# A change to a kernel

A Trainium2 kernel in raw Bass. Each change is traced through the code before it is run; then its result is given, and at the end why.

## The inputs

From the reference program:

~~~python
kernel_name = 'mk_hybrid_d2_jaxref_r8_ca6d5e'
~~~

The reference program's inputs, by name, type and shape:

~~~text
L0_attn_a_X: float32 [16, 256, 128]
L0_attn_a_W_q: float32 [128, 256]
L0_attn_a_W_k: float32 [128, 256]
L0_attn_a_W_v: float32 [128, 256]
L0_attn_a_W_o: float32 [256, 128]
L0_attn_a_lambda_q1: float32 [8, 16]
L0_attn_a_lambda_k1: float32 [8, 16]
L0_attn_a_lambda_q2: float32 [8, 16]
L0_attn_a_lambda_k2: float32 [8, 16]
L0_attn_a_rms_scale: float32 [32]
L0_attn_b_Wq: float32 [128, 128]
L0_attn_b_Wk: float32 [128, 128]
L0_attn_b_Wv: float32 [128, 128]
L0_attn_b_Wo: float32 [128, 128]
L0_ffn_gate_w: float32 [128, 8]
L0_ffn_gate_b: float32 [8]
L0_ffn_sh_w1: float32 [128, 512]
L0_ffn_sh_b1: float32 [512]
L0_ffn_sh_w2: float32 [512, 128]
L0_ffn_sh_b2: float32 [128]
L0_ffn_ew1: float32 [8, 128, 512]
L0_ffn_eb1: float32 [8, 512]
L0_ffn_ew2: float32 [8, 512, 128]
L0_ffn_eb2: float32 [8, 128]
L1_attn_a_Wq: float32 [128, 128]
L1_attn_a_bq: float32 [128]
L1_attn_a_Wk: float32 [128, 128]
L1_attn_a_bk: float32 [128]
L1_attn_a_Wv: float32 [128, 128]
L1_attn_a_bv: float32 [128]
L1_attn_b_gamma1: float32 [128]
L1_attn_b_W_in: float32 [384, 128]
L1_attn_b_conv_w: float32 [192, 1, 4]
L1_attn_b_conv_b: float32 [192]
L1_attn_b_W_gates: float32 [384, 192]
L1_attn_b_b_gates: float32 [384]
L1_attn_b_forget_base: float32 [192]
L1_attn_b_W_out: float32 [128, 192]
L1_attn_b_gamma2: float32 [128]
L1_attn_b_W_grow: float32 [512, 128]
L1_attn_b_W_shrink: float32 [128, 256]
L1_ffn_norm1_w: float32 [128]
L1_ffn_norm2_w: float32 [128]
L1_ffn_wq: float32 [128, 128]
L1_ffn_wk: float32 [128, 128]
L1_ffn_wv: float32 [128, 128]
L1_ffn_wo: float32 [128, 128]
L1_ffn_router_w: float32 [128, 8]
L1_ffn_sh_gate: float32 [128, 256]
L1_ffn_sh_up: float32 [128, 256]
L1_ffn_sh_down: float32 [256, 128]
L1_ffn_e_gate: float32 [8, 128, 256]
L1_ffn_e_up: float32 [8, 128, 256]
L1_ffn_e_down: float32 [8, 256, 128]
~~~

## The kernel

This version passes the check below. Parts that the changes do not touch are left out, as marked.

~~~python
from contextlib import ExitStack
import concourse.bass as bass
from concourse import mybir
F32 = mybir.dt.float32
F32R = mybir.dt.float32r
BF16 = mybir.dt.bfloat16
I32 = mybir.dt.int32
U32 = mybir.dt.uint32
ALU = mybir.AluOpType
ACT = mybir.ActivationFunctionType
AX = mybir.AxisListType.X
P = 128
D = 128
SEQ = 256
NSEQ = 16
TPS = SEQ // P
BLK = 512
TPB = BLK // P
NBLK = NSEQ * SEQ // BLK
# ... lines 20 to 29 left out
EARLY = NBLK - 2
# ... lines 31 to 34 left out
        self.eng, self.sem, self.base, self.n = eng, sem, base, 0
# ... lines 36 to 39 left out
class Stage:
    closed = []
    def __init__(self, nc):
        self.nc, self.ctx, self.sems = nc, ExitStack(), []
    def sb(self, name, shape, dt=F32):
        return self.ctx.enter_context(self.nc.sbuf_tensor(name, shape, dt))
    def bank(self, name, banks=1):
        return self.ctx.enter_context(self.nc.psum_tensor(name, [P, 512 * banks], F32))
    def sem(self, name):
        s = self.nc.alloc_semaphore(name)
        self.sems.append(s)
        return s
# ... lines 52 to 59 left out
def sparse_constants(nc, ctx, G):
    C = {}
    C["before"] = ctx.enter_context(nc.sbuf_tensor("before", [P, P], BF16))
    C["ones"] = ctx.enter_context(nc.sbuf_tensor("ones", [P, P], BF16))
    C["ids"] = ctx.enter_context(nc.sbuf_tensor("ids", [P, 2, NTT], F32))
    C["rank"] = ctx.enter_context(nc.sbuf_tensor("rank", [P, E], F32))
    C["eidx"] = ctx.enter_context(nc.sbuf_tensor("eidx", [P, E], F32))
    C["ebase"] = ctx.enter_context(nc.sbuf_tensor("ebase", [P, E], F32))
    C["thr"] = ctx.enter_context(nc.sbuf_tensor("thr", [P, CAP // TILE], F32))
    C["kidx"] = ctx.enter_context(nc.sbuf_tensor("kidx", [P, NTAB], F32))
    C["krow"] = ctx.enter_context(nc.sbuf_tensor("krow", [P, NTAB], F32))
    C["slot"] = ctx.enter_context(nc.sbuf_tensor("slot", [P, TILE // P], F32))
    C["e_one"] = ctx.enter_context(nc.sbuf_tensor("e_one", [P, E], F32))
    G["mean"] = ctx.enter_context(nc.sbuf_tensor("mean", [P, NT], F32))
    G["rs"] = ctx.enter_context(nc.sbuf_tensor("rs", [P, NT], F32))
    G["xs"] = [ctx.enter_context(nc.sbuf_tensor(f"xs{c}", [P, NTT, ROWW], F32)) for c in range(2)]
    G["gelu"] = {n: ctx.enter_context(nc.sbuf_tensor(f"gelu_{n}", [P] + s, F32))
                 for n, s in dict(gw=[E], gb=[E], b2=[D], bs1=[4], be1=[E, 4], ws1=[512], ws2=[4, D]).items()}
    G["swiglu"] = {n: ctx.enter_context(nc.sbuf_tensor(f"swiglu_{n}", [P] + s, F32))
                   for n, s in dict(gw=[E], nw=[1], ws1=[512], ws2=[2, D]).items()}
# ... lines 80 to 85 stand in the diff
    G["Mrun"] = ctx.enter_context(nc.sbuf_tensor("Mrun", [P, E], BF16))
    G["spread"] = {n: ctx.enter_context(nc.sbuf_tensor(f"spread_{n}", [P, k], F32R)) for n, k in (("one", 528), ("q", 512), ("k", 512))}
    G["rows_zero"] = nc.alloc_semaphore("rows_zero")
    G["XBUF"] = nc.dram_tensor("xbuf", (E * CAP, ROWW), F32, kind="Internal").ap()
    G["YBUF"] = nc.dram_tensor("ybuf", (2 * NTOK, D), F32, kind="Internal").ap()
class Router:
    def __init__(self, nc, st, tag, G, kind, tiles):
        self.G, self.gelu, self.T, self.K = G, kind == "gelu", tiles, G[kind]
        sb, sem = (lambda n, s, d=F32: st.sb(f"{tag}_{n}", s, d)), (lambda n: st.sem(f"{tag}_{n}"))
# ... lines 95 to 108 left out
    def read_logits(self, dve, n, lp):
        if self.gelu:
            dve.tensor_tensor(self.lg[:, :, :], self.seen(lp), self.per_expert(self.K["gb"][:, :]), ALU.add).then_inc(self.route_step, 1)
# ... lines 112 to 178 left out
def sparse_expert_stage(nc, tag, kind, G, w):
    X, ident, C, XBUF, YBUF = G["X"], G["ident"], G["C"], G["XBUF"], G["YBUF"]
    gelu = kind == "gelu"
    SRC = X if gelu else G["Y"]
    CH = 4 if gelu else 2
# ... lines 184 to 193 left out
    sb, sem = (lambda n, s, d=F32: st.sb(f"{tag}_{n}", s, d)), (lambda n: st.sem(f"{tag}_{n}"))
    spare = sb("spare", [P, 1])
    mean, rs = G["mean"], G["rs"]
    xs, K = G["xs"], G[kind]
    gw, ws1, ws2 = K["gw"], K["ws1"], K["ws2"]
# ... lines 199 to 202 left out
    xT = [sb(f"xT{k}", [P, BLK]) for k in range(3)]
    xL = [sb(f"xL{k}", [P, BLK]) for k in range(NBLK - EARLY)]
# ... lines 205 to 211 stand in the diff
    remk, rowk, expk = [sb(n, [P, NTAB]) for n in ("remk", "rowk", "expk")]
    inv = sb("inv", [P, NTAB, HT])
    tab = sb("tab", [P, 2, NTAB], I32)
    xr = [sb(f"xr{k}", [P, HT, ROWW]) for k in range(RING)]
    g = [sb(f"g{k}", [P, CH, TILE]) for k in range(2)]
    idx = [sb(f"idx{k}", [P, HT], U32) for k in range(NI)]
    yo = [sb(f"yo{k}", [P, HT, D]) for k in range(RING)]
    if gelu:
        gb, b2, bs1, be1 = K["gb"], K["b2"], K["bs1"], K["be1"]
        b1 = [a[:, 512:516] for a in wt]
        eb2 = [a[:, 516:644] for a in wt]
    else:
        nw = K["nw"]
        ss = sb("ss", [P, 2, BLK])
        s = [sb(f"s{k}", [P, 512]) for k in range(2)]
    hb = [st.bank(f"{tag}_hb{k}") for k in range(4)]
    outb, xtb, misc, posb = [st.bank(f"{tag}_{n}") for n in ("out", "xt", "misc", "pos")]
    sh_out, turn_bank = [outb, posb], [xtb, posb, misc, xtb]
# ... lines 230 to 238 stand in the diff
    xn_ready, copy_ready = sem("xn_ready"), sem("copy_ready")
    xT_psum, xT_ready, lg_psum, pos_psum = [sem(n) for n in ("xT_psum", "xT_ready", "lg_psum", "pos_psum")]
    sh_h_psum, sh_s_ready, sh_g_ready, sh_psum, sh_added = [sem(n) for n in ("sh_h_psum", "sh_s_ready", "sh_g_ready", "sh_psum", "sh_added")]
    tab_step, tab_ready, ex_ready, fx_ready, w_step = [sem(n) for n in ("tab_step", "tab_ready", "ex_ready", "fx_ready", "w_step")]
# ... lines 243 to 245 left out
    NCONST = G["consts"]
# ... lines 247 to 254 left out
    with st.block() as block:
        @block.sync
        def _(sp):
# ... lines 258 to 277 left out
            for q in range(4):
                if q == 0:
                    for r in range(RING):
                        sp.wait_ge(back[r], NBACK * ((NTILE + RING - 1 - r) // RING))
                    sp.wait_ge(sh_added, EARLY)
# ... lines 283 to 313 left out
        def _(act):
            act.wait_ge(consts_in, NCONST)
            def turned(b):
                k = TURNS.index(b)
                act.wait_ge(xT_psum, k + 1)
# ... lines 319 to 340 stand in the diff
            act.wait_ge(route.dst_ready, 1)
            act.activation(l2[:, :, :], l2[:, :, :], ACT.Exp)
# ... lines 343 to 346 left out
            def tile_turned(k, q):
                act.wait_ge(t_psum, k + 1)
                act.activation(xT[q][:, 0:TILE], xtb[:, 0:TILE], ACT.Identity, scale=1.0 if gelu else nw[:, :]).then_inc(t_ready, 1)
            def hidden(k, q, r):
# ... lines 351 to 358 left out
                else:
# ... lines 360 to 362 left out
                    act.activation(s[q][:, 0:2 * TILE], hb[2 * q][:, 0:2 * TILE], ACT.Silu).then_inc(s_ready, 1)
# ... lines 364 to 371 left out
            for q in range(4):
                act.wait_ge(returned[q], 32)
                for t in range(q * 8, (q + 1) * 8):
                    last = act.activation(xs[1][:, t, 0:D], xs[1][:, t, 0:D], ACT.Identity, scale=W1_[:, t:t + 1])
                last.then_inc(scaled, 1)
        @block.vector
        def _(dve):
            def norm_late():
# ... lines 380 to 383 left out
                    else:
                        last = dve.tensor_scalar(xs[0][:, t, 0:D], src[:, PAD + t, :], rs[:, PAD + t:PAD + t + 1], None, ALU.mult)
# ... lines 386 to 393 stand in the diff
            def base_rows(b):
                dve.tensor_tensor(XB[:, b + 1, :, :], XB[:, b + 1, :, :], xs[0][:, b * TPB:(b + 1) * TPB, 0:D], ALU.add).then_inc(base_added, 1)
            def base_bias(b):
                dve.wait_ge(base_added, 2 * b + 1)
                dve.tensor_tensor(XB[:, b + 1, :, :], XB[:, b + 1, :, :], b2[:, :].unsqueeze(1).to_broadcast([P, TPB, D]), ALU.add).then_inc(base_added, 1)
            def add_result(b):
                dve.wait_ge(sh_psum, b + 1)
                if gelu:
# ... lines 402 to 416 stand in the diff
            route.first_gaps(dve, 0, l2[:, LATE.start:NTT, :])
            route.first_ranks(dve, 0)
# ... lines 419 to 427 left out
            dve.memset(spare[:, :], 0.0).then_inc(route.route_step, 1)
# ... lines 429 to 431 left out
            dve.tensor_copy(nE[:, :], tot).then_inc(tab_step, 1)
# ... lines 433 to 441 left out
            dve.wait_ge(tab_step, 1)
# ... lines 443 to 462 left out
            dve.memset(spare[:, :], 0.0).then_inc(tab_ready, 1)
# ... lines 464 to 523 left out
            if gelu:
                ch(dve.scalar_tensor_tensor(den[:, :], S[:, :], 1e-9, e2[:, :], ALU.mult, ALU.add))
                shared_part(EARLY)
            else:
                ch(dve.reciprocal(den[:, :], S[:, :]))
                dve.scalar_tensor_tensor(d2[:, :], e2[:, :], 1.0, den[:, :], ALU.subtract, ALU.mult).then_inc(fx_ready, 1)
                shared_part(EARLY)
                dve.wait_ge(ex_ready, 2)
                ch(dve.tensor_copy(den[:, :], e2[:, :]))
            numbers(0)
            ch(dve.tensor_scalar(S[:, :], den[:, :], 1.0, None, ALU.add))
# ... lines 535 to 541 stand in the diff
                if k > 0:
                    result(k - 1)
# ... lines 544 to 548 left out
            if not gelu:
                for b in range(EARLY, NBLK):
                    shared_hidden(b)
            ch = Chain(dve, w_step, W_STEPS)
            for q in range(4):
                dve.wait_ge(returned[q], 32)
                if q == 3:
                    dve.wait_ge(sh_added, NBLK)
# ... lines 557 to 566 left out
        def _(pe):
            def turn(b):
                k = TURNS.index(b)
                if b == EARLY:
                    pe.wait_ge(xn_ready, 1)
                if k > 2:
                    pe.wait_ge(xT_ready, k)
                bank = turn_bank[min(k, 3)]
                for t in range(TPB):
                    last = pe.transpose(bank[:, t * P:(t + 1) * P], xs[0][:, b * TPB + t, 0:D], ident[:, :])
                last.then_inc(xT_psum, 1)
            def logits():
                pe.wait_ge(xT_ready, 3)
                for n in range(NBLK - EARLY):
                    for t in range(TPB):
                        k = n * TPB + t
                        last = pe.matmul(misc[:, k * E:(k + 1) * E], xL[n][:, t * P:(t + 1) * P], gw[:, :], start=True, stop=True)
                last.then_inc(lg_psum, 1)
# ... lines 585 to 595 stand in the diff
                for t in range(NL):
                    pe.matmul(tot, C["ones"][:, :], route.Mb[:, t, :], start=t == 0, stop=False)
                pe.matmul(tot, C["ones"][:, :], G["Mrun"][:, :], start=False, stop=True).then_inc(pos_psum, 1)
            def shared_second(n):
                if n == NBLK - 1:
# ... lines 601 to 627 stand in the diff
            shared_second(EARLY - 2)
            shared_second(EARLY - 1)
            def tile_turn(k):
# ... lines 631 to 634 left out
                for h in range(HT):
                    last = pe.transpose(xtb[:, h * P:(h + 1) * P], xr[r][:, h, 0:D], ident[:, :])
# ... lines 637 to 645 left out
            def tile_second(k):
                q = k % 2
                e = pe.value_load(tab[0:1, 1, bass.ds(k, 1)], min_val=0, max_val=E - 1)
                pe.wait_ge(g_ready, k + 1)
# ... lines 650 to 661 stand in the diff
                if k + 1 < NTILE:
                    tile_turn(k + 1)
# ... lines 664 to 667 left out
            for b in range(EARLY, NBLK):
                shared_first(b)
            for b in range(EARLY, NBLK):
                shared_second(b)
    st.close()
def make_globals(nc, ctx):
    G = {}
    G["X"] = ctx.enter_context(nc.sbuf_tensor("X", [P, NT, D], F32))
    G["ident"] = ctx.enter_context(nc.sbuf_tensor("ident", [P, P], F32))
# ... lines 677 to 680 left out
def load_constants(sp, G, wg, ws):
    gelu, swiglu, consts_in = G["gelu"], G["swiglu"], G["consts_in"]
    sp.dma_start(gelu["gw"][:, :], wg["gate_w"]).then_inc(consts_in, 16)
    sp.dma_start(gelu["gb"][:, :], wg["gate_b"].rearrange("(a e) -> a e", a=1).to_broadcast([P, E])).then_inc(consts_in, 16)
    sp.dma_start(gelu["b2"][:, :], wg["sh_b2"].rearrange("(a d) -> a d", a=1).to_broadcast([P, D])).then_inc(consts_in, 16)
    sp.dma_start(gelu["bs1"][:, :], wg["sh_b1"].rearrange("(c p) -> p c", p=P), allow_slow_non_contiguous=True).then_inc(consts_in, 16)
    sp.dma_start(gelu["be1"][:, :, :], wg["eb1"].rearrange("e (c p) -> p e c", p=P), allow_slow_non_contiguous=True).then_inc(consts_in, 16)
    sp.dma_start(gelu["ws1"][:, :], wg["sh_w1"]).then_inc(consts_in, 16)
    sp.dma_start(gelu["ws2"][:, :, :], wg["sh_w2"].rearrange("(c p) d -> p c d", p=P)).then_inc(consts_in, 16)
    sp.dma_start(swiglu["gw"][:, :], ws["gate_w"]).then_inc(consts_in, 16)
    sp.dma_start(swiglu["nw"][:, :], ws["norm_w"].rearrange("(p a) -> p a", a=1)).then_inc(consts_in, 16)
    sp.dma_start(swiglu["ws1"][:, 0:256], ws["sh_gate"]).then_inc(consts_in, 16)
    sp.dma_start(swiglu["ws1"][:, 256:512], ws["sh_up"]).then_inc(consts_in, 16)
    sp.dma_start(swiglu["ws2"][:, :, :], ws["sh_down"].rearrange("(c p) d -> p c d", p=P)).then_inc(consts_in, 16)
def init_globals(nc, G, x):
# ... lines 696 to 699 left out
    X, ident, C = G["X"], G["ident"], G["C"]
# ... lines 701 to 754 left out
def attention_stage(nc, tag, kind, G, w):
    X, Y, ident = G["X"], G.get("Y"), G["ident"]
    diff, full, masked = kind == "diff", kind == "full", kind != "full"
    NMAP, QUAD, NQ = 16, 4, 4
# ... lines 759 to 762 left out
    VW = NV * DV
# ... lines 764 to 768 left out
    SCALE = float(DH) ** -0.5
    XS = X[:, :, :].rearrange("p (s t) d -> p s t d", t=TPS)
    YS = Y[:, :, :].rearrange("p (s t) d -> p s t d", t=TPS) if full else None
# ... lines 772 to 778 stand in the diff
    half, epsr = sb("half", [P, 32]), sb("epsr", [P, TPS])
    nil, inv_dv, eps_dv = sb("nil", [P, TPS]), sb("inv_dv", [P, 16]), sb("eps_dv", [P, 16])
    xn = sb("xn", [P, TPS, D])
    xT = sb("xT", [P, SEQ])
    split = not diff
    QT = F32R if split else F32
# ... lines 785 to 787 left out
    MROW = 3 * DH if split else DH
# ... lines 789 to 799 left out
    ctx = sb("ctx", [P, TPS, VW])
# ... lines 801 to 826 left out
    sbank, tbank = st.bank(f"{tag}_s", 2), st.bank(f"{tag}_t", 2)
    shared = [st.bank(f"{tag}_misc{k}") for k in range(2)]
    mbank, obank = st.bank(f"{tag}_mt"), st.bank(f"{tag}_ot")
# ... lines 830 to 832 left out
    s_psum, s_free, pool_chain = sem("s_psum"), sem("s_free"), sem("pool_chain")
    t_psum, t_free, p_used, o_free = sem("t_psum"), sem("t_free"), sem("p_used"), sem("o_free")
    ot_read, ob_full, mt_full, mt_read = sem("ot_read"), sem("ob_full"), sem("mt_full"), sem("mt_read")
# ... lines 836 to 842 left out
        before = ["T", "D", "QK0", "QK1", "QK2", "QK3", "V", "T1", "D1"]
# ... lines 844 to 846 left out
        before = ["T", "QK0", "QK1", "QK2", "QK3", "V", "T1", "QK0n"]
# ... lines 848 to 890 left out
    RXS = [a[:, :, :].rearrange("p (s t) c -> p s t c", t=TPS) for a in G["xs"]]
# ... lines 892 to 895 left out
    route = Router(nc, st, tag, G, R, TPB)
    rxT = sb("rxT", [P, BLK])
    rlp = mbank[:, SEQ:SEQ + TPB * E]
    if "clear" in w:
# ... lines 900 to 905 stand in the diff
    with st.block() as block:
        @block.sync
        def _(sp):
# ... lines 909 to 920 left out
            if "clear" in w:
# ... lines 922 to 925 left out
                sp.wait_ge(G["consts_in"], G["consts"])
# ... lines 927 to 932 left out
        def _(pool):
# ... lines 934 to 998 left out
            def causal(n, h, r):
                j = 2 - 2 * h
                pool.wait_ge(t_free, n * 2 + h + 2)
# ... lines 1002 to 1023 left out
            def route_norm(q):
# ... lines 1025 to 1027 left out
                last.then_inc(rxn_ready, 1)
# ... lines 1029 to 1081 left out
        def _(act):
            def take(m, out, in_, **how):
# ... lines 1084 to 1086 left out
                act.activation(out, in_, ACT.Identity, **how).then_inc(misc_read, 1)
            def x_turned(m, misc):
                take(m, xT[:, :], misc[:, 0:SEQ], scale=insc[:, :] if full else 1.0)
            def dense(m, n, misc):
                act.wait_ge(misc_full, m + 1)
                act.activation(high[:, :], misc[:, :], ACT.Identity).then_inc(dense_high, 1)
# ... lines 1093 to 1105 left out
            def exp(n, h, r):
# ... lines 1107 to 1110 left out
                act.activation(Pm[r][:, j:j + 2, :], tbank[:, :].rearrange("p (j k) -> p j k", j=2)[:, :, 0:PW], ACT.Exp, scale=SCALE).then_inc(t_free, 1)
            def products(n):
                act.wait_ge(p_used, n + 2)
                act.activation(OT[:, :], obank[:, 0:NS * SEQ], ACT.Identity).then_inc(ot_read, 1)
# ... lines 1115 to 1123 left out
            act.activation(Pm[1][:, :, :].rearrange("p j (c k) -> p (j c) k", k=P), ident[:, :].unsqueeze(1).to_broadcast([P, QUAD * PW // P, P]),
                           ACT.Exp, scale=0.0).then_inc(p_filled, 1)
# ... lines 1126 to 1140 left out
            def route_turned(j, h, m, misc):
                act.wait_ge(misc_full, m + 1)
                act.wait_ge(misc_read, m)
                act.activation(rxT[:, h * SEQ:(h + 1) * SEQ], misc[:, 0:SEQ], ACT.Identity, scale=1.0 if route.gelu else route.K["nw"][:, :]).then_inc(misc_read, 1)
            def route_copied(j, h):
                act.wait_ge(rxn_ready, 2 * j + h + 1)
                act.activation(RXS[1][:, 2 * j + h, :, 0:D], RXS[0][:, 2 * j + h, :, 0:D], ACT.Identity).then_inc(rcopy_ready, 1)
# ... lines 1148 to 1153 left out
            def second_norm(b):
                act.wait_ge(xhat_ready, b + 1)
# ... lines 1156 to 1161 stand in the diff
                    for g in range(NQ):
                        n = b * NQ + g
                        exp(n, 0, g % 2)
                        products(n)
                        if full and g == 0:
                            squares_of_next(b, offset(i, p))
                        elif full and g == 2 and b + 2 < NSEQ:
                            second_norm(b + 2)
                        if g == 3:
                            if starts and p == 1 and split:
# ... lines 1172 to 1188 left out
                        elif g == 2 and b + 1 < NSEQ:
# ... lines 1190 to 1192 left out
                        elif g == 3 and b + 2 < NSEQ:
                            if starts and p == 1 and not split:
                                route_turned(i - 1, 1, use(i, p, "RT1"), bank_of(i, p, "RT1"))
                            if split:
                                dense(use(i, p, "D"), b + 2, bank_of(i, p, "D"))
                            else:
# ... lines 1199 to 1213 stand in the diff
        @block.vector
        def _(dve):
            for j, s in enumerate([s_free, t_free, p_used, o_free, mt_read, rs_next_ready] + [p_masked] * masked):
                dve.memset(credit[:, j:j + 1], 0.0).then_inc(s, 1)
            def stat(b):
                if full and b > 2:
# ... lines 1220 to 1228 left out
            def norm(b):
# ... lines 1230 to 1232 left out
                last.then_inc(xhat_ready if full else xn_ready, 1)
# ... lines 1234 to 1280 left out
            def top(n, h, r, lead_in=False):
# ... lines 1282 to 1297 left out
                last.then_inc(s_free, 1)
            def with_max(n, g, q, read=None):
# ... lines 1300 to 1302 left out
                dve.tensor_tensor(Q2[g % 2][:, :], Q1[q][:, g * SEQ:(g + 1) * SEQ].bitcast(F32), mbank[:, 0:SEQ], ALU.add).then_inc(mt_read, 1)
            def reciprocals(k):
                dve.wait_ge(o_free, k * NQ + 2)
# ... lines 1306 to 1388 left out
            def route_norm(q):
# ... lines 1390 to 1392 left out
                last.then_inc(rxn_ready, 1)
# ... lines 1394 to 1457 left out
            dve.wait_ge(G["consts_in"], G["consts"])
# ... lines 1459 to 1462 left out
            for key in sorted(steps):
                for step in steps[key]:
                    if step is next_stat:
# ... lines 1466 to 1471 stand in the diff
        @block.tensor
        def _(pe):
# ... lines 1474 to 1476 left out
            def turn(b, m, misc):
                free_bank(m)
                pe.wait_ge(xn_ready, b + 1)
                for t in range(TPS):
                    last = pe.transpose(misc[:, t * P:(t + 1) * P], xn[:, t, :], ident[:, :])
                last.then_inc(misc_full, 1)
            def project_dense(m, misc, turned):
                free_bank(m)
                pe.wait_ge(misc_read, turned + 1)
# ... lines 1486 to 1488 left out
            def project(m, k, misc, turned=None):
                free_bank(m)
                if split:
                    if turned is not None:
                        pe.wait_ge(misc_read, turned + 1)
# ... lines 1494 to 1501 left out
                if turned is not None:
                    pe.wait_ge(misc_read, turned + 1)
# ... lines 1504 to 1528 left out
            def scores(n, h, g, q, first=False):
                last = n >= NSEQ * NQ
                if not last:
                    pe.wait_ge(s_free, n * 2 + h + 1)
                if not first:
                    pe.wait_ge(t_free, (n - 2) * 2 + h + 1)
                    if h == 0:
                        pe.wait_ge(mt_read, n)
# ... lines 1537 to 1539 left out
                gs, qs = (g, q) if first else ((g + 2) % NQ, q if g < 2 else 1 - q)
# ... lines 1541 to 1544 left out
                if not last:
                    score(h, gs, qs, 1).then_inc(s_psum, 1)
                if not first:
                    score_t(h, g, q, 1).then_inc(t_psum, 1)
            def weigh(n, g, q):
                pe.wait_ge(p_masked if masked else t_free, n * 2 + 1)
# ... lines 1551 to 1563 left out
            def turn_max(n, r):
                pe.wait_ge(mt_read, n + 1)
                pe.wait_ge(s_free, n * 2 + 3)
# ... lines 1567 to 1576 left out
            def project_out(m, misc, turned):
                free_bank(m)
                pe.wait_ge(misc_read, turned + 1)
# ... lines 1580 to 1607 left out
            def route_turn(j, h, m, misc):
                free_bank(m)
                pe.wait_ge(rxn_ready, 2 * j + h + 1)
                for t in range(TPS):
                    last = pe.transpose(misc[:, t * P:(t + 1) * P], RXS[0][:, 2 * j + h, t, 0:D], ident[:, :])
                last.then_inc(misc_full, 1)
            def route_logits(turned):
# ... lines 1615 to 1620 stand in the diff
                    for g in range(NQ):
                        n = b * NQ + g
                        if g == 0 and (p or not isinstance(i, int) or i):
                            pe.wait_ge(misc_read, (use(i, 0, "QK3") if p else use(i - 1, 1, "QK3")) + 1)
                        elif g == 2 and b + 1 < NSEQ:
                            pe.wait_ge(misc_read, use(i, p, "QK1") + 1)
                        scores(n + 2, 0, g, p)
                        if split:
                            weigh(n, (g - 1) % NQ, p if g else 1 - p)
                        if ends and (p, g) == (0, 0):
                            pe.wait_ge(mt_read, n + 2)
                            route_logits(use(i - 1, 1, "RT1"))
                        elif ends and (p, g) == PLACE:
                            pe.wait_ge(mt_read, n + 2)
                            route.prefix(pe, i - 2, rlp)
                        if n + 1 < NSEQ * NQ:
                            turn_max(n + 1, (g + 1) % 2)
                        if not split:
                            weigh(n, (g - 1) % NQ, p if g else 1 - p)
                        if g == 3:
                            if starts and p == 1 and split:
                                route_turn(i - 1, 1, use(i, p, "RT1"), bank_of(i, p, "RT1"))
                            turn_ctx(b, use(i, p, "ctxT"), bank_of(i, p, "ctxT"))
                        scores(n + 2, 1, g, p)
# ... lines 1645 to 1650 stand in the diff
                            if split:
                                project(use(i, p, "QK0"), 0, bank_of(i, p, "QK0"), lead["D1"] if isinstance(i, int) and b == 0 else use(i, 0, "D") if p else use(i - 1, 1, "D"))
                            project(use(i, p, "QK1"), 1, bank_of(i, p, "QK1"))
                        elif g == 1:
                            project(use(i, p, "QK2"), 2, bank_of(i, p, "QK2"))
                            values(use(i, p, "V"), bank_of(i, p, "V"))
                        elif g == 2:
                            project(use(i, p, "QK3"), 3, bank_of(i, p, "QK3"))
                            if b + 2 < NSEQ:
                                turn(b + 2, use(i, p, "T"), bank_of(i, p, "T"))
# ... lines 1661 to 1672 left out
            pe.wait_ge(G["consts_in"], G["consts"])
            pair(1, True, False)
# ... lines 1675 to 1682 stand in the diff
def attn_args(kind, a):
    if kind == "diff":
# ... lines 1685 to 1689 left out
def single_head_stage(nc, tag, G, w):
    X, ident = G["X"], G["ident"]
    XS = X[:, :, :].rearrange("p (s t) d -> p s t d", t=TPS)
    S0 = PAD // TPS
    SCALE = float(D) ** -0.5
    st = Stage(nc)
    sb, sem = (lambda n, s, d=F32: st.sb(f"{tag}_{n}", s, d)), (lambda n: st.sem(f"{tag}_{n}"))
    spare = sb("spare", [P, 1])
# ... lines 1698 to 1710 left out
    xT_psum, xT_ready, qk_psum, qk_ready, v_psum, v_ready = [sem(n) for n in ("xT_psum", "xT_ready", "qk_psum", "qk_ready", "v_psum", "v_ready")]
    s_psum, m_ready, nm_ready, p_ready, pT_psum, pT_ready, rinv_ready, o_psum, x_done = [sem(n) for n in ("s_psum", "m_ready", "nm_ready", "p_ready", "pT_psum", "pT_ready", "rinv_ready", "o_psum", "x_done")]
    with st.block() as block:
# ... lines 1714 to 1734 left out
        def _(act):
            def turned(b):
                act.wait_ge(xT_psum, b + 1)
                act.activation(xT[:, :], xb[:, 0:SEQ], ACT.Identity).then_inc(xT_ready, 1)
            def queries_keys(b, q):
                act.wait_ge(qk_psum, b + 1)
                act.activation(QT[q][:, :], qkb[:, 0:SEQ], ACT.Identity, bias=bq[:, :])
                act.activation(KT[q][:, :], qkb[:, SEQ:2 * SEQ], ACT.Identity, bias=bk[:, :]).then_inc(qk_ready, 1)
            def probabilities(b, q):
                act.wait_ge(nm_ready, b + 1)
                for t in range(TPS):
                    last = act.activation(Pm[:, t, :], scb[q][:, t * SEQ:(t + 1) * SEQ], ACT.Exp, bias=nm[q][:, t:t + 1],
                                          scale=SCALE, accum_out=rsum[q][:, t:t + 1])
# ... lines 1748 to 1754 left out
            def step(b, p, ahead=2):
                act.wait_ge(pT_psum, b + 1)
                act.activation(PT[:, :, :].rearrange("p k q -> p (k q)"), ptb[:, :], ACT.Identity).then_inc(pT_ready, 1)
# ... lines 1758 to 1769 left out
        def _(dve):
            dve.memset(spare[:, :], 0.0).then_inc(x_done, 1)
# ... lines 1772 to 1827 left out
        def _(pe):
            def turn(b):
                pe.wait_ge(xn_ready, b + 1)
                for t in range(TPS):
                    last = pe.transpose(xb[:, t * P:(t + 1) * P], xn[:, t, :], ident[:, :])
                last.then_inc(xT_psum, 1)
            def project(b):
                pe.wait_ge(xT_ready, b + 1)
# ... lines 1836 to 1877 left out
HID = 192
HC = HID // 2
CONV = 4
def recurrence_stage(nc, tag, G, w):
    X, Y, ident, GT, VT = G["X"], G["Y"], G["ident"], G["GT"], G["VT"]
# ... lines 1883 to 1887 left out
    sb, sem = (lambda n, s, d=F32: st.sb(f"{tag}_{n}", s, d)), (lambda n: st.sem(f"{tag}_{n}"))
    wg, wout, cw, cb, hbg, ca, one = [G[n] for n in ("wg", "wout", "cw", "cb", "hbg", "ca", "one")]
    bg, fb, sp_ = sb("bg", [HC, 4]), sb("fb", [HC, 2]), sb("sp", [HC, 4])
    win, g1 = sb("win", [D, 4 * HC]), sb("g1", [P, 1])
    wgr, wsh, g2 = sb("wgr", [D, 4 * P]), sb("wsh", [P, 2, D]), sb("g2", [P, 1])
    spare, credit = sb("spare", [P, 1]), sb("credit", [P, 4])
    epst, half, quarter = sb("epst", [P, 4]), sb("half", [P, TPB]), sb("quarter", [HC, 1])
    stats, mv = sb("stats", [P, TPB, 6]), [sb(f"mv{k}", [P, TPB, 2]) for k in range(2)]
# ... lines 1896 to 1902 stand in the diff
    rows = lambda a: a.rearrange("p c (t d) -> p (c t) d", d=D)
    parts = lambda a: a.rearrange("p (t d) -> p t d", d=D)
# ... lines 1905 to 1909 left out
    xT_psum, xT_ready, gate_psum, gate_done, v_psum, v_done = [sem(n) for n in ("xT_psum", "xT_ready", "gate_psum", "gate_done", "v_psum", "v_done")]
# ... lines 1911 to 1917 left out
    with st.block() as block:
        @block.sync
        def _(sp):
            sp.dma_start(win[:, :], w["W_in"]).then_inc(w_in, 16)
            sp.dma_start(g1[:, :], w["gamma1"].rearrange("(p a) -> p a", a=1)).then_inc(w_in, 16)
            for dst, src in ((fb, "forget_base"), (bg, "b_gates"), (cb, "conv_b")):
                sp.dma_start(dst[:, :], w[src].rearrange("(c p) -> p c", p=HC), allow_slow_non_contiguous=True).then_inc(r_in, 16)
            sp.dma_start(cw[:, :, :], w["conv_w"].rearrange("(c p) a k -> p c (a k)", p=HC)).then_inc(r_in, 16)
            sp.dma_start(wg[:, :, :], w["W_gates"].rearrange("(c p) g -> p c g", p=HC)).then_inc(r_in, 16)
            sp.dma_start(wout[:, :, :], w["W_out"].rearrange("(c p) d -> p c d", p=HC)).then_inc(r_in, 16)
# ... lines 1928 to 1971 left out
        def _(act):
# ... lines 1973 to 1976 left out
            act.activation(sp_[:, 2:4], sp_[:, 0:2], ACT.Exp, scale=-1.0).then_inc(prep, 1)
            act.wait_ge(prep, 3)
            act.activation(sp_[:, 0:2], sp_[:, 2:4], ACT.Ln, bias=one[:, :]).then_inc(prep, 1)
# ... lines 1980 to 1990 left out
            def gate(b, k):
                act.wait_ge(g_psum, b * 4 + k + 1)
                act.activation(gates[:, part_of(k), :], parts(ub[k][0:HC, :]), ACT.Tanh, scale=0.5, bias=hbg[:, k:k + 1]).then_inc(gates_ready, 1)
            def decay(b):
# ... lines 1995 to 2009 left out
                act.activation(be, rows(al[b % 2][:, :, :]), ACT.Square).then_inc(sq_ready, 1)
                act.wait_ge(sq_ready, b + 1)
                act.activation(be, be, ACT.Sqrt, scale=-0.25, bias=quarter[:, :]).then_inc(be_ready, 1)
# ... lines 2013 to 2029 left out
        def _(dve):
# ... lines 2031 to 2050 left out
            def take_in(b):
                dve.wait_ge(xT_psum, b + 1)
                dve.tensor_scalar(xT[:, b % 2, :], xb[:, :], g1[:, :], None, ALU.mult).then_inc(xT_ready, 1)
# ... lines 2054 to 2077 left out
            def scan(b):
# ... lines 2079 to 2081 left out
                dve.scalar_tensor_tensor(rows(xg[:, :, :]), gates[:, 2 * TPB:4 * TPB, :], one[:, :], rows(vc[q][:, :, :]), ALU.add, ALU.mult).then_inc(xi_ready, 1)
# ... lines 2083 to 2093 left out
            def gated(b):
                dve.wait_ge(h_ready, b + 1)
                dve.tensor_tensor(hh[b % 2][:, :, :], hh[b % 2][:, :, :], GB[:, b, :, :], ALU.mult).then_inc(gh_ready, 1)
# ... lines 2097 to 2186 left out
        def _(pe):
            pe.wait_ge(w_in, 32)
            def turn(b, ready, full):
                pe.wait_ge(ready, b + 1)
                for t in range(TPB):
                    last = pe.transpose(xb[:, t * P:(t + 1) * P], xn[:, t, :], ident[:, :])
                last.then_inc(full, 1)
            def project_in(b, first, full):
                for k in (first, first + 1):
                    last = pe.matmul(ub[k][0:HC, :], win[:, k * HC:(k + 1) * HC], xT[:, b % 2, :], start=True, stop=True)
                last.then_inc(full, 1)
# ... lines 2198 to 2238 left out
            for b in range(NBLK):
                pe.wait_ge(xT_ready, b + 1)
# ... lines 2241 to 2273 left out
def network(nc, a, out):
    Stage.closed = []
    with ExitStack() as ctx:
        G = make_globals(nc, ctx)
# ... lines 2278 to 2282 left out
        G["Y"] = ctx.enter_context(nc.sbuf_tensor("Y", [P, NT, D], F32))
# ... lines 2284 to 2312 left out
~~~

## The check

Each version is built for the chip and then run in the instruction-level simulator with its race detector on. The run must end, and the outputs must be finite and agree with the reference within bounds. A version can fail by a data race, a semaphore race, a deadlock, NaN or inf, wrong values, a read of memory that it has not written, or a refusal by the build. The simulator fills memory that was never written with NaN and refuses most reads of bytes that still belong to an earlier tile.

## Change 1, to the kernel above

~~~diff
--- before.py
+++ after.py
@@ -80,6 +80,7 @@
     G["consts_in"], G["x_first"], G["x_rest"] = [nc.alloc_semaphore(n) for n in ("consts_in", "x_first", "x_rest")]
     G["consts"] = 16 * 12
     G["C"] = C
+    G["gs0"] = ctx.enter_context(nc.sbuf_tensor("gs0", [P, 4, BLK], F32))
     G["l2"] = ctx.enter_context(nc.sbuf_tensor("l2", [P, NTT, E], F32))
     G["d2"] = ctx.enter_context(nc.sbuf_tensor("d2", [P, NTT], F32))
     G["dst"] = ctx.enter_context(nc.sbuf_tensor("dst", [P, NTT, 2], U32))
@@ -205,7 +206,7 @@
     l2, d2 = G["l2"], G["d2"]
     e2, S, den = [sb(n, [P, NTT]) for n in ("e2", "S", "den")]
     W0, W1_ = sb("W0", [P, NTT]), sb("W1_", [P, NTT])
-    gs = [sb(f"gs{k}", [P, CH, BLK]) for k in range(2)]
+    gs = [G["gs0"][:, 0:CH, :], sb("gs1", [P, CH, BLK])]
     nE, cE, endE, stE, cA, cB = [sb(n, [P, E]) for n in ("nE", "cE", "endE", "stE", "cA", "cB")]
     cmp_ = sb("cmp", [P, E, CAP // TILE])
     inside, ge, pk, rowe = [sb(n, [P, NTAB, E]) for n in ("inside", "ge", "pk", "rowe")]
@@ -230,9 +231,9 @@
     LATE = range(EARLY * TPB, NTT)
     NL = len(LATE)
     lp, pos, tot = misc[:, 0:NL * E], posb[:, 0:NL * E], posb[:, NL * E:NL * E + E]
-    TURNS = [0] + list(range(EARLY, NBLK)) + list(range(1, EARLY))
+    TURNS = [1] + list(range(EARLY, NBLK)) + list(range(2, EARLY))
     turned_of = lambda b: xT[b % 3] if b < EARLY else xL[b - EARLY]
-    result_of = lambda b: sh_out[b % 2] if b < EARLY else sh_out[(b + 1) % 2]
+    result_of = lambda b: outb if b == 0 else sh_out[(b + 1) % 2]
     sent = w["sent"]
     route = Router(nc, st, tag, G, kind, NL)
     consts_in, experts_in, biases_set, weights_ready = G["consts_in"], sem("experts_in"), sem("biases_set"), sem("weights_ready")
@@ -319,22 +320,22 @@
                 act.activation(turned_of(b)[:, :], turn_bank[min(k, 3)][:, :], ACT.Identity, scale=1.0 if gelu else nw[:, :]).then_inc(xT_ready, 1)
             def shared(n):
                 for c in range(CH):
-                    act.wait_ge(sh_h_psum, n * 4 + c + 1)
+                    act.wait_ge(sh_h_psum, (n - 1) * 4 + c + 1)
                     if gelu:
                         if c == 0 and n > 1:
                             act.wait_ge(sh_psum, n - 1)
                         act.activation(gs[n % 2][:, c, :], hb[c][:, :], ACT.Gelu_apprx_tanh, bias=bs1[:, c:c + 1]).then_inc(sh_g_ready, 1)
                     else:
-                        if n > 0:
-                            act.wait_ge(sh_g_ready, (n - 1) * CH + c + 1)
+                        if n > 1:
+                            act.wait_ge(sh_g_ready, (n - 2) * CH + c + 1)
                         act.activation(ss[:, c, :], hb[c][:, :], ACT.Silu).then_inc(sh_s_ready, 1)
             for b in TURNS[0:4]:
                 turned(b)
-            shared(0)
-            turned(2)
+            shared(1)
+            turned(3)
             act.wait_ge(xn_ready, 1)
             act.activation(xs[1][:, LATE.start:NTT, 0:D], xs[0][:, LATE.start:NTT, 0:D], ACT.Identity).then_inc(copy_ready, 1)
-            for b in range(1, EARLY):
+            for b in range(2, EARLY):
                 shared(b)
                 if b + 2 < EARLY:
                     turned(b + 2)
@@ -386,8 +387,8 @@
                 last.then_inc(xn_ready, 1)
             def shared_hidden(n):
                 for c in range(CH):
-                    dve.wait_ge(sh_s_ready, n * CH + c + 1)
-                    dve.wait_ge(sh_h_psum, n * 4 + CH + c + 1)
+                    dve.wait_ge(sh_s_ready, (n - 1) * CH + c + 1)
+                    dve.wait_ge(sh_h_psum, (n - 1) * 4 + CH + c + 1)
                     if c == 0 and n > 1:
                         dve.wait_ge(sh_psum, n - 1)
                     dve.tensor_tensor(gs[n % 2][:, c, :], ss[:, c, :], hb[CH + c][:, :], ALU.mult).then_inc(sh_g_ready, 1)
@@ -402,15 +403,19 @@
                     dve.wait_ge(base_added, 2 * b + 2)
                 dve.tensor_tensor(XB[:, b + 1, :, :], XB[:, b + 1, :, :], result_of(b)[:, :].rearrange("p (t d) -> p t d", d=D), ALU.add).then_inc(sh_added, 1)
             def shared_part(n):
-                if not gelu and n < EARLY:
-                    shared_hidden(n)
-                if gelu and 1 <= n <= EARLY:
-                    base_rows(n - 1)
-                    base_bias(n - 1)
-                if n >= 2:
-                    add_result(n - 2)
+                if not gelu and n + 1 < EARLY:
+                    shared_hidden(n + 1)
+                if gelu and 1 <= n < EARLY:
+                    base_rows(n)
+                    base_bias(n)
+                if 2 <= n <= EARLY:
+                    add_result(n - 1)
             norm_late()
             dve.wait_ge(consts_in, NCONST)
+            if gelu:
+                base_rows(0)
+                base_bias(0)
+            add_result(0)
             dve.wait_ge(lg_psum, 1)
             route.read_logits(dve, 0, lp)
             route.first_max(dve, 0)
@@ -535,7 +540,6 @@
             ch(dve.reciprocal(W0[:, :], S[:, :]))
             ch(dve.tensor_tensor(W1_[:, :], e2[:, :], W0[:, :], ALU.mult))
             assert ch.n == W_STEPS
-            shared_part(EARLY + 1)
             for k in range(NTILE):
                 if k + 1 < NTILE:
                     numbers(k + 1)
@@ -585,11 +589,11 @@
             def shared_first(n):
                 pe.wait_ge(xT_ready, TURNS.index(n) + 1)
                 for c in range(4):
-                    if n > 0:
+                    if n > 1:
                         if gelu or c >= CH:
-                            pe.wait_ge(sh_g_ready, (n - 1) * CH + c % CH + 1)
+                            pe.wait_ge(sh_g_ready, (n - 2) * CH + c % CH + 1)
                         else:
-                            pe.wait_ge(sh_s_ready, (n - 1) * CH + c + 1)
+                            pe.wait_ge(sh_s_ready, (n - 2) * CH + c + 1)
                     pe.matmul(hb[c][:, :], ws1[:, c * P:(c + 1) * P], turned_of(n)[:, :], start=True, stop=True).then_inc(sh_h_psum, 1)
             def places():
                 route.prefix(pe, 0, pos)
@@ -601,27 +605,30 @@
                     pe.wait_ge(y_ready, NTILE)
                 elif n >= EARLY:
                     pe.wait_ge(sh_added, EARLY)
-                elif n > 1:
-                    pe.wait_ge(sh_added, n - 1)
-                elif n == 1:
-                    pe.wait_ge(tab_step, 1)
-                pe.wait_ge(sh_g_ready, (n + 1) * CH)
+                elif n > 0:
+                    pe.wait_ge(sh_added, max(n - 1, 1))
+                    if n == 2:
+                        pe.wait_ge(tab_step, 1)
+                if n > 0:
+                    pe.wait_ge(sh_g_ready, n * CH)
                 for t in range(TPB):
                     for c in range(CH):
                         last = pe.matmul(result_of(n)[:, t * D:(t + 1) * D], gs[n % 2][:, c, t * P:(t + 1) * P], ws2[:, c, :], start=c == 0, stop=c == CH - 1)
                 last.then_inc(sh_psum, 1)
-            for b in TURNS[0:3]:
+            pe.wait_ge(consts_in, NCONST)
+            turn(1)
+            shared_second(0)
+            for b in TURNS[1:3]:
                 turn(b)
-            pe.wait_ge(consts_in, NCONST)
             logits()
-            turn(1)
-            shared_first(0)
             turn(2)
             shared_first(1)
+            turn(3)
+            shared_first(2)
             places()
-            shared_second(0)
-            shared_first(2)
-            for b in range(3, EARLY):
+            shared_second(1)
+            shared_first(3)
+            for b in range(4, EARLY):
                 turn(b)
                 shared_second(b - 2)
                 shared_first(b)
@@ -650,12 +657,12 @@
                 if k >= 1:
                     pe.wait_ge(y_ready, k)
                 else:
-                    pe.wait_ge(sh_added, EARLY - 1)
+                    pe.wait_ge(sh_added, EARLY)
                 for h in range(HT):
                     for c in range(CH):
                         last = pe.matmul(outb[:, h * D:(h + 1) * D], g[q][:, c, h * P:(h + 1) * P], w2[:, bass.ds(e, 1), c, :].rearrange("p a d -> p (a d)"), start=c == 0, stop=c == CH - 1)
                 last.then_inc(o_psum, 1)
-            pe.wait_ge(xT_ready, NBLK)
+            pe.wait_ge(xT_ready, NBLK - 1)
             tile_turn(0)
             pe.wait_ge(experts_in, NEXP)
             for k in range(NTILE):
@@ -772,7 +779,7 @@
     S0 = PAD // TPS
     st = Stage(nc)
     sb, sem = (lambda n, s, d=F32: st.sb(f"{tag}_{n}", s, d)), (lambda n: st.sem(f"{tag}_{n}"))
-    spare, spare2 = sb("spare", [P, 1]), sb("spare2", [P, 1])
+    spare, spare2, spare3 = [sb(n, [P, 1]) for n in ("spare", "spare2", "spare3")]
     epst = sb("epst", [P, 4])
     stats, mv = sb("stats", [P, TPS, 6]), sb("mv", [P, TPS, 2])
     rs, rs2, rs3 = sb("rs", [P, TPS]), sb("rs2", [P, TPS]), sb("rs3", [P, TPS])
@@ -900,6 +907,10 @@
         zero, zero_set = sb("zero", [P, 16 * ROWW]), sem("zero_set")
         CLEARS = E * CAP // P // 16
     rxn_ready, rcopy_ready = sem("rxn_ready"), sem("rcopy_ready")
+    ex_turned, ex_xT, ex_h, ex_s, ex_g = [sem(n) for n in ("ex_turned", "ex_xT", "ex_h", "ex_s", "ex_g")]
+    EXB = [sbank[:, 0:512], sbank[:, 512:1024], tbank[:, 0:512], tbank[:, 512:1024]]
+    if full:
+        ex_silu = sb("ex_silu", [P, 2, BLK])
     NROOT = 5 if full else 1
     NNORM = 5 if diff else 1
     NWIN = 16 * (1 + (4 + P // DV if diff else 0) + (1 if full else 0))
@@ -1156,6 +1167,15 @@
                 for t in range(TPS):
                     last = act.activation(xn[:, t, :], YS[:, b + S0, t, :], ACT.Identity, scale=rs3[:, t:t + 1])
                 last.then_inc(xn_ready, 1)
+            def expert_turned():
+                act.wait_ge(ex_turned, 1)
+                act.activation(rxT[:, :], mbank[:, :], ACT.Identity, scale=1.0 if route.gelu else route.K["nw"][:, :]).then_inc(ex_xT, 1)
+            def expert_hidden(c):
+                act.wait_ge(ex_h, c + 1)
+                if route.gelu:
+                    act.activation(G["gs0"][:, c, :], EXB[c], ACT.Gelu_apprx_tanh, bias=route.K["bs1"][:, c:c + 1]).then_inc(ex_g, 1)
+                else:
+                    act.activation(ex_silu[:, c, :], EXB[c], ACT.Silu).then_inc(ex_s, 1)
             def pair(i, starts, ends):
                 for p in range(2):
                     b = i * 2 + p
@@ -1199,15 +1219,22 @@
                                 quads(use(i, p, "QK0"), 0, p, bank_of(i, p, "QK0"))
                         if ends and p == 0 and g == 0:
                             route_copied(i - 2, 1)
+                        if n == NSEQ * NQ - 2:
+                            expert_turned()
             pair(0, False, False)
             act.wait_ge(G["consts_in"], G["consts"])
             pair(1, True, False)
             for i in range(2, NP - 1):
                 pair(i, True, True)
             pair(NP - 1, False, True)
+            act.activation(spare3[:, :], ident[:, 0:1], ACT.Gelu_apprx_tanh if route.gelu else ACT.Silu)
             products(NSEQ * NQ)
             context(NSEQ * NQ, 3, None)
+            for c in range(4 if diff else 2):
+                expert_hidden(c)
             ctx_turned(NEND, tail_bank[0])
+            for c in range(2 if split and route.gelu else 0):
+                expert_hidden(2 + c)
             if full:
                 squares_of_next(NSEQ, NEND)
                 squares_of_next(NSEQ + 1, NEND + 2)
@@ -1466,6 +1493,11 @@
                         step(NSEQ, NEND)
                     elif step not in ahead:
                         step(NSEQ)
+            if full:
+                for c in range(2):
+                    dve.wait_ge(ex_s, c + 1)
+                    dve.wait_ge(ex_h, c + 3)
+                    dve.tensor_tensor(G["gs0"][:, c, :], ex_silu[:, c, :], EXB[2 + c], ALU.mult).then_inc(ex_g, 1)
             add_y(NSEQ, NEND + 1, tail_bank[1])
             if not full:
                 next_stat(NSEQ + 1, NEND + 2)
@@ -1615,6 +1647,19 @@
                 pe.wait_ge(misc_read, turned + 1)
                 for t in range(TPB):
                     pe.matmul(rlp[:, t * E:(t + 1) * E], rxT[:, t * P:(t + 1) * P], route.K["gw"][:, :], start=True, stop=True)
+            def expert_turn():
+                pe.wait_ge(mt_read, NSEQ * NQ + 1)
+                pe.wait_ge(rxn_ready, 2)
+                for t in range(TPB):
+                    last = pe.transpose(mbank[:, t * P:(t + 1) * P], RXS[0][:, t // TPS, t % TPS, 0:D], ident[:, :])
+                last.then_inc(ex_turned, 1)
+            def expert_first(c):
+                if c == 0:
+                    pe.wait_ge(ex_xT, 1)
+                    pe.wait_ge(s_free, NSEQ * NQ * 2 + 1)
+                elif c == 2:
+                    pe.wait_ge(t_free, NSEQ * NQ * 2 + 1)
+                pe.matmul(EXB[c], route.K["ws1"][:, c * P:(c + 1) * P], rxT[:, :], start=True, stop=True).then_inc(ex_h, 1)
             def pair(i, starts, ends):
                 for p in range(2):
                     b = i * 2 + p
@@ -1645,6 +1690,8 @@
                         turn_back(n)
                         if starts and p == 1 and g == RA:
                             route_turn(i - 1, 0, use(i, p, "RT0"), bank_of(i, p, "RT0"))
+                        if n == NSEQ * NQ - 2:
+                            expert_turn()
                         if g < 3 and b + 1 >= NSEQ:
                             continue
                         if g == 0:
@@ -1675,8 +1722,12 @@
             for i in range(2, NP - 1):
                 pair(i, True, True)
             pair(NP - 1, False, True)
+            for c in range(2):
+                expert_first(c)
             weigh(NSEQ * NQ, 3, 1)
             turn_back(NSEQ * NQ)
+            for c in range(2, 4):
+                expert_first(c)
             turn_ctx(NSEQ, NEND, tail_bank[0])
             project_out(NEND + 1, tail_bank[1], NEND)
     st.close()
@@ -1896,7 +1947,8 @@
     rs, rq = [[sb(f"{n}{k}", [P, TPB]) for k in range(2)] for n in ("rs", "rq")]
     r2, r3 = sb("r2", [P, TPB]), sb("r3", [P, TPB])
     xn, xT = sb("xn", [P, TPB, D]), sb("xT", [P, 2, BLK])
-    taps, vc, al, hh = [[sb(f"{n}{k}", [HC, 2, BLK]) for k in range(2)] for n in ("taps", "vc", "al", "hh")]
+    taps, vc, al = [[sb(f"{n}{k}", [HC, 2, BLK]) for k in range(2)] for n in ("taps", "vc", "al")]
+    hh = [G["gs0"][0:HC, 2 * k:2 * k + 2, :] for k in range(2)]
     xg, be = sb("xg", [HC, 2, BLK]), G["xs"][0][0:HC, 0:2 * TPB, 0:D]
     gt, mm = G["xs"][0][:, 2 * TPB:4 * TPB, 0:D], G["xs"][0][:, 4 * TPB:6 * TPB, 0:D]
     gates = G["xs"][1][0:HC, 0:4 * TPB, 0:D]
~~~

### Trace

1. Hunks in order.
 - New global `gs0` [P,4,512] F32, 8 KiB per partition.
 - Sparse `gs[0]` becomes a view of it.
 - `TURNS` drops block 0; `result_of` changes the banks.
 - ACT `shared`, DVE `shared_hidden`, `shared_part` and PE `shared_first`/`shared_second` are renumbered from block 1.
 - DVE adds block 0 early, and `shared_part(EARLY + 1)` goes.
 - The PE opening is reordered; `tile_second` waits `sh_added` EARLY; `xT_ready` NBLK-1.
 - Attention gains `spare3`, five `ex_*` semaphores, `EXB` (halves of `sbank` and `tbank`), `ex_silu`, and expert steps on ACT, DVE and PE.
 - Recurrence `hh` becomes two views of `gs0`.

2. Attention, `expert_turn`. NSEQ*NQ = 64, so it runs at n = 62. It waits `mt_read` 65: one credit plus 64 `with_max`. Does it block something that DVE needs? `turn_max(63)` was issued earlier in the same trip. Block 15 with g = 2 takes `continue`, and the next PE instruction that waits is `scores(65, 0)`, which waits `mt_read` 65 as well. Nothing is therefore held back that was not held back there already.

3. Bank use of `mbank`. It is written whole, over `rlp` too. `turn_max(64)` never runs (`n + 1 < NSEQ * NQ`). The last `route_logits` is at (0,0) of the last pair, n = 56. `route.prefix` is at `PLACE`, whose value is left out. At n ≤ 62 it is followed by `turn_max(n + 1)` into the same bank, so DVE's read of it must fall before that in the ordering. Only `PLACE` = (1,3) would write after n = 62; the printed lines do not show its value.

4. `rxT`. ACT overwrites it after `ex_turned`, which comes from the last transpose. PE's `route_logits` matmuls precede it, and the Trainium skill's TensorE page says matmuls start and complete in program order. No `route_turned` follows, because `starts` is False in the last pair. The rows are `RXS[0][:, t // TPS, t % TPS]`, sequences 0 and 1, which is block 0; `rxn_ready` 2 covers both.

5. `expert_first`. c = 0 waits `s_free` 129 = credit + 128 `top` calls; `turn_max(63)` already waited 63*2+3 = 129, so the value is reached. c = 2 waits `t_free` 129 = credit + 128 `exp` calls, and `scores` writes no more of `tbank` after h = 1 of n = 65. Each `EXB[c]` is 512 fp32, exactly one bank. The operands `ws1` and `rxT` are SBUF, and PE waited `consts` after pair 0.

6. Tail order, is there a cycle? PE: first(0), first(1), `weigh`, `turn_back`, first(2), first(3), `turn_ctx`. ACT: `products(64)`, `context`, hidden(0..3) for diff or 0..1 otherwise, `ctx_turned`, then hidden(2..3) for the split gelu kind. PE needs ACT's `ex_xT`, issued after n = 62, and `ot_read` from `products`, which stands ahead of the hidden steps. DVE's full-kind product waits `ex_s` 2 and `ex_h` 4. Nobody waits `ex_g`, so that block cannot hold another engine through it.

7. Legality and bytes of that product. `tensor_tensor` reads `ex_silu` in SBUF and `EXB[2 + c]` in PSUM, a single PSUM input. ws1 columns are gate 0..255 and up 256..511, so chunk c pairs with 2+c, as in `shared_hidden`. The gelu kind fills four chunks of `gs0`, swiglu two; the sparse view is `0:CH`. `ex_silu` exists only for full; that full pairs with swiglu is implied by the DVE branch, though the call sites are left out. `tail_bank` is also left out.

8. Can `gs0` be clobbered before the sparse stage? Only `hh` and `gs[0]` share it. The recurrence also uses `G["xs"][0]` for `be`, `gt` and `mm`, and the sparse stage takes its rows for early blocks from `xs[0]`, so the recurrence cannot lie between an attention and its sparse stage. `hh` views are [96,2,512], the old shape, on disjoint halves.

9. Sparse, PE opening. TURNS = [1,6,7,2,3,4,5]. turn(1) → `xtb`, second(0) → `outb`, turn(6) → `posb`, turn(7) → `misc`, logits after `xT_ready` 3. turn(2) has k = 3, waits 3, and reuses `xtb`; turn(3) waits 4. ACT does turned 1,6,7,2, shared(1), turned(3). shared_first(1) needs `xT_ready` 1, and shared_first(2) needs 4. `xT[b % 3]`: turned(4) overwrites slot 1 after shared(2) saw `sh_h_psum` beyond 4, so first(1) has read it. The total is 7, matching `NBLK - 1`.

10. Does second(0) start too early? It has no `sh_g_ready` wait, since its data came from the previous stage's block. It relies on the stage boundary as `xs`, `l2` and `X` do; the body of `st.block` is not printed. `ws2` is covered by the moved `consts_in` wait.

11. Result banks: 0 out, 1 out, 2 pos, 3 out, 4 pos, 5 out, 6 pos, 7 out. second(1) waits `sh_added` 1 (result 0 read). second(2) waits 1 and `tab_step` 1, which frees `posb` from `tot`. second(3) waits 2, second(4) waits 3 (result 2 read), second(5) waits 4 (result 3 read). second(6) waits 6, and tile 0 on `outb` waits 6, covering result 5.

12. DVE counts. Early: base 0 (`base_added` 2), add 0 after `sh_psum` 1. PE reaches second(0) with only the constants wait, so DVE is not stuck ahead of `read_logits`. shared_part(0) does hidden(1), and so on to part(4) with hidden(5); parts 1..5 do base 1..5; parts 2..6 add 1..5. The removed part(7) held only the add of 5, now in part(6). `base_added` for b = 5 waits 11 then 12, consistent.

13. Cycle check, swiglu. hidden(3) in part(2) waits `sh_psum` 2, second(1), after `places`; the old hidden(2) in part(2) waited for second(0), also after `places`. PE first(2) waits `sh_g_ready` 1..2 from part(0), the same slot as before. hidden(5) waits `sh_psum` 4: second(3) needs `sh_added` 2 from part(2) and `sh_g_ready` 6 from part(2). add(5) in part(6) needs second(5), `sh_g_ready` 10 from part(4), `sh_added` 4 from part(4). All earlier, so no cycle.

14. Reuse of `gs0`: shared(2) or hidden(2) waits `sh_psum` 1, i.e. second(0) finished reading. Late blocks: first(6) raises `sh_h_psum` from 20, and shared(6) waits 5*4+1 = 21; second(7) waits 7*CH.

15. Early base add: does a reader of old X block 0 remain? `norm_late` reads LATE tiles only, `xs[0]` is merely read, and SP's first return waits `sh_added` EARLY, after base 5.

16. Space: recurrence and gelu sparse are neutral, swiglu sparse grows 4 KiB, attention about 8 KiB (full about 12), single head 8 KiB. The totals cannot be formed from the printed lines; semaphore use grows by five per attention stage.

17. Weighing: no printed line fails. The riskiest new access is `expert_turn` overwriting all of `mbank`, closed by the `mt_read` 65 wait. Open points are `PLACE`, `tail_bank` and space. The forecast is a pass.

Verdict before the run: it passes the check (chance of passing: 78 in 100).

### Result

The version passed the check.

## Why change 1 passed

A near version read memory that it had not written, or went out of bounds:

~~~text
RuntimeError: Attempt to read data for sbuf tensor A1_spare3 (id: 45) accessed memory that's potentially conflicting with
  - unit (line 45, 
~~~

From that version to this one:

~~~diff
--- before.py
+++ after.py
@@ -1228,5 +1228,5 @@
                 pair(i, True, True)
             pair(NP - 1, False, True)
-            act.activation(spare3[:, :], spare3[:, :], ACT.Gelu_apprx_tanh if route.gelu else ACT.Silu)
+            act.activation(spare3[:, :], ident[:, 0:1], ACT.Gelu_apprx_tanh if route.gelu else ACT.Silu)
             products(NSEQ * NQ)
             context(NSEQ * NQ, 3, None)
~~~

The place where the near version broke is the one-column activation placed before `products(NSEQ * NQ)`, likely there to load the Gelu or Silu table ahead of `expert_hidden`. Its destination `spare3` is a fresh stage tensor: the printed lines show its declaration and this activation, and no other writer. The passing line reads `ident[:, 0:1]`, a global that the same stage already uses, for the `Pm[1]` fill on ACT and for the PE transposes. `spare3` is only the output and no printed line reads it.

The near version read `spare3[:, :]` into itself. The message names `A1_spare3` as the tensor being read and says that the memory is "potentially conflicting with" `unit`; the rest is cut off. Those bytes had no write under that name and likely still belonged to a tensor of an earlier stage. The rule comes from the check: most reads of bytes that still belong to an earlier tile are refused. Changing only the input operand cleared the refusal.

The larger moves also hold. `gs0` keeps block 0's hidden values until `shared_second(0)` has read them, because the overwrite for block 2 waits `sh_psum` 1; and `expert_turn` waits `mt_read` 65 before it takes the whole of `mbank`.

The trace in hindsight. The forecast was right. Step 3's inference that DVE's read of the prefix result must precede `turn_max(n + 1)` is not established: the printed waits of `turn_max` are on `mt_read` and `s_free`. Steps 2, 5, 11 and 14 carry the pass; recounted, `mt_read` 65, `s_free` and `t_free` 129, the banks out, out, pos, out, pos, out, pos, out, and `sh_psum` 1 all agree with the code.

The gap is the `spare3` activation: step 1 lists "`spare3`" and no later step asks who writes the operand that it reads, though that is where the near version failed. Step 8 inferred the stage order; step 10 rested on the unprinted body of `st.block`; steps 3 and 7 left `PLACE` and `tail_bank` open; step 16 had no space total. The run settles these for the checker and says nothing of the chip.

To carry over. When a change adds a throwaway activation on a new scratch tensor, check that its input operand was written under that name earlier; a result that nobody uses does not excuse the read.
